# A change to a kernel

A Trainium2 kernel in raw Bass. Each change is traced through the code before it is run; then its result is given, and at the end why.

## The inputs

From the reference program:

~~~python
kernel_name = 'mk_hybrid_d1_jaxref_r4_0a2a10'
~~~

The reference program's inputs, by name, type and shape:

~~~text
L0_attn_a_x: float32 [4, 1024, 256]
L0_attn_a_W_in: float32 [3, 256, 256]
L0_attn_a_b_in: float32 [3, 256]
L0_attn_a_params_log: float32 [3, 256]
L0_attn_a_W_mid: float32 [2, 256, 256]
L0_attn_a_b_mid: float32 [2, 256]
L0_attn_a_w1_w: float32 [256, 256]
L0_attn_a_w1_b: float32 [256]
L0_attn_a_w2_w: float32 [256, 256]
L0_attn_a_w2_b: float32 [256]
L0_attn_a_ln_g: float32 [256]
L0_attn_a_ln_b: float32 [256]
L0_attn_b_Wq: float32 [512, 256]
L0_attn_b_Wkv_down: float32 [64, 256]
L0_attn_b_Wk_up: float32 [512, 64]
L0_attn_b_Wv_up: float32 [512, 64]
L0_attn_b_Wo: float32 [256, 512]
L0_ffn_weight: float32 [256, 256]
L0_ffn_bias: float32 [256]
L0_ffn_so_conv_w: float32 [64, 4]
L0_ffn_so_conv_b: float32 [64]
L0_ffn_so_gamma: float32 [64]
L0_ffn_so_beta: float32 [64]
L0_ffn_so_lin_w: float32 [256, 64]
L0_ffn_so_lin_b: float32 [256]
L0_ffn_si_conv_w: float32 [64, 4]
L0_ffn_si_conv_b: float32 [64]
L0_ffn_si_gamma: float32 [64]
L0_ffn_si_beta: float32 [64]
L0_ffn_si_lin_w: float32 [256, 64]
L0_ffn_si_lin_b: float32 [256]
~~~

## The kernel

This version passes the check below. Parts that the changes do not touch are left out, as marked.

~~~python
import math
from contextlib import ExitStack
import concourse.bass as bass
from concourse import mybir
F32 = mybir.dt.float32
F16 = mybir.dt.float16
BF16 = mybir.dt.bfloat16
ALU = mybir.AluOpType
ACT = mybir.ActivationFunctionType
X = mybir.AxisListType.X
P = 128
ROWS = 4096
D = 256
# ... lines 14 to 16 left out
TPC = CH // P
NT = ROWS // P
BATCH = 4
TIME = ROWS // BATCH
NH = 8
HD = 64
TOPK = 32
ROUNDS = TOPK // 8
EPS = 1e-5
PI = 3.141592653589793
ROUND_MAGIC = 1.5 * 2.0 ** 23
TWO_PI_HI = 6.28125
TWO_PI_LO = 2.0 * PI - TWO_PI_HI
TAKEN = -3.0e38
M_UNIT = 64.0
SM_SCALE = HD ** -0.5
P_SHIFT = 8 * math.log(2.0) / SM_SCALE
RING = TIME // P
GROUP = 4
GROUPS = NH // 2
# ... lines 37 to 42 stand in the diff
                        so_conv_w, so_conv_b, so_gamma, so_beta, so_lin_w, so_lin_b,
                        si_conv_w, si_conv_b, si_gamma, si_beta, si_lin_w, si_lin_b, out):
    ctx = ExitStack()
    with ctx:
        def sb(name, shape, dt=F32):
            return ctx.enter_context(nc.sbuf_tensor(name, shape, dt))
        def sem(name):
            return ctx.enter_context(nc.semaphore(name))
        x_rows = x_in.rearrange("b (n p) c -> p (b n) c", p=P)
        out_rows = out.rearrange("b (n p) c -> p (b n) c", p=P)
        x = sb("x", [P, NT, D])
        rs = sb("rs", [P, NT, 2])
        ident = sb("ident", [P, P])
        ident16 = sb("ident16", [P, P], F16)
        minus_ident16 = sb("minus_ident16", [P, P], F16)
        q_store = nc.dram_tensor("q_store", [2, AHEAD, NH, HD, TIME], F16)
# ... lines 59 to 93 left out
        def carve(shape, dt=F32, parts=P):
            n = 1
            for s in shape:
                n *= s
            words = n if dt == F32 else (n + 1) // 2
            a = arena[0:parts, room[0]:room[0] + words]
            room[0] += words
            assert room[0] <= ARENA, room[0]
            if dt != F32:
                a = a.bitcast(dt)
            if len(shape) == 2:
                a = a.rearrange("p (a b) -> p a b", a=shape[0])
            if len(shape) == 3:
                a = a.rearrange("p (a b c) -> p a b c", a=shape[0], b=shape[1])
            return a
# ... lines 109 to 128 left out
        front_at = room[0]
        turned = [[carve([KB2, CH]) for _ in range(2)] for _ in range(2)]
        pa, pb = carve([KB2, CH]), carve([KB2, CH])
        ta, tb = carve([KB2, CH]), carve([KB2, CH])
        v = [carve([KB2, CH]) for _ in range(2)]
        g = v
        after_setup = room[0]
        h = [[carve([KB2, CH]) for _ in range(2)] for _ in range(2)]
        outT, outT2, y1T = carve([KB2, CH]), carve([KB2, CH]), carve([KB2, CH])
        yhat = carve([TPC, D])
        yst6, ymv = carve([TPC, 6]), carve([TPC, 2])
        yve, yrs = carve([TPC]), carve([TPC])
        room[0] = 0
        z_rows = (zrow, carve([TPC, D]))
        front_row = (zrow, arena[:, front_at:front_at + TPC * D].rearrange("p (a b) -> p a b", a=TPC))
# ... lines 144 to 150 stand in the diff
        ex = [carve([2, D]) for _ in range(2)]
        exr = [carve([2, D]) for _ in range(2)]
        sm = [carve([2]) for _ in range(2)]
        rinv = [carve([2]) for _ in range(2)]
        dd = [carve([2, D]) for _ in range(2)]
        sx = [carve([D]) for _ in range(2)]
        sxT = [carve([KB2, P]) for _ in range(2)]
        xb = [carve([D]) for _ in range(2)]
        fs = [carve([D]) for _ in range(2)]
        gs = [carve([D]) for _ in range(2)]
        ob = [carve([D]) for _ in range(2)]
        obx = [carve([D]) for _ in range(2)]
        after_ffn = room[0]
        room[0] = after_rows
        pr = carve([RING, CH])
        pr_hi = [carve([TIME // P, CH], F16) for _ in range(2)]
        pr_lo = [carve([TIME // P, CH], F16) for _ in range(2)]
# ... lines 168 to 172 left out
        kB = [carve([TIME], F16) for _ in range(2)]
        kA = [carve([TIME], F16) for _ in range(2)]
        lat = [carve([TIME // P, 1 + 2 * HD], F16) for _ in range(2)]
        mx = [carve([TPC]) for _ in range(2)]
        mx_half = [carve([TPC, 2]) for _ in range(2)]
        mx_row = [carve([TPC], F16) for _ in range(2)]
# ... lines 179 to 182 left out
        oT = [carve([NH // 2, P]) for _ in range(2)]
# ... lines 184 to 201 left out
        ps = [psum[:, i, :] for i in range(8)]
# ... lines 203 to 224 left out
        s_z = sem("s_z")
        s_zh = sem("s_z_half_chunk_pool")
        s_tps = sem("s_zT_psum")
# ... lines 228 to 230 left out
        n_p = sem("n_next_rstd")
# ... lines 232 to 311 left out
        LN_FFN1, LN_ATTN, LN_FFN2 = NCH, 2 * NCH, 3 * NCH
        ITEMS = NH * 2
        KT = TIME // P
        MX = TPC
        L_STEPS = 10
        ALL = BATCH * ITEMS
        FINALS = TIME // P
        QUERY_AT = {(0, 0): (1, 0), (1, 0): (1, 1), (4, 0): (2, 0), (5, 0): (2, 1), (7, 0): (3, 0), (8, 0): (3, 1),
                    (12, 0): (4, 0), (13, 0): (4, 1)}
        OUT_TURN_AT = {(1, 1): 0, (2, 1): 1, (3, 1): 2, (4, 1): 3, (6, 1): 4, (7, 1): 5, (13, 1): 6, (15, 1): 7}
        OUT_FINAL_AT = {(2, 0): 0, (3, 0): 1, (5, 1): 2, (6, 0): 3, (9, 0): 4, (10, 0): 5, (14, 1): 6, (0, 1): 7}
        TURN_AT = {(8, 1): (0, 0), (9, 1): (0, 1), (10, 1): (1, 0), (11, 1): (1, 1)}
        KEYS_AT = {(11, 0): 0, (12, 1): 1}
        LATENT_AT = {(14, 0): 0, (15, 0): 1}
        ROWS_AT = {(2, 4): 0, (2, 5): 1, (3, 4): 2, (3, 5): 3, (6, 4): 4, (6, 5): 5, (9, 4): 6, (9, 5): 7}
        BESIDE = (4, 3)
# ... lines 328 to 335 stand in the diff
            11: (("query", 0, 0, 7), ("latent", 0, None, 3)),
            12: (("query", 0, 1, 7),),
            13: (("query", 0, 2, 7),),
            14: (("query", 0, 3, 7), ("turn", 1, 0, 2), ("turn", 1, 1, 3)),
            15: (("keys", 1, None, 7),),
            16: (("query", 1, 0, 7), ("latent", 1, None, 3)),
            17: (("query", 1, 1, 7),),
            18: (("query", 1, 2, 7),),
            19: (("query", 1, 3, 7), ("turn", 2, 0, 2), ("turn", 2, 1, 3)),
            20: (("keys", 2, None, 7),),
            21: (("query", 2, 0, 7),),
            22: (("query", 2, 1, 7), ("latent", 2, None, 3)),
            23: (("query", 2, 2, 7),),
            24: (("query", 2, 3, 7), ("turn", 3, 0, 2), ("turn", 3, 1, 3)),
            25: (("keys", 3, None, 7),),
            26: (("query", 3, 0, 7), ("latent", 3, None, 3)),
# ... lines 352 to 355 left out
        group_of = {("ffn", 0): NCH, ("ffn", 1): NCH + 1}
        for B in range(BATCH + 1):
            for what in ((("ffn", 2 * B + 2),) if B + 1 < BATCH else ()) + (
                    (("out", 2 * B - 3),) if B > 1 else ()) + (
                    (("ffn", 2 * B + 3),) if B + 1 < BATCH else ()) + (
                    (("out", 2 * B - 2),) if B else ()) + (
                    (("out", 2 * B - 1),) if B == BATCH else ()):
                group_of[what] = NCH + len(group_of)
# ... lines 364 to 368 left out
        def over_chunks(engine, step):
            for n in range(NCH):
                step(n, n % 2, behind=n > 0, ahead1=n + 1 < NCH, ahead2=n + 2 < NCH, ahead4=n + 4 < NCH)
# ... lines 372 to 436 left out
        def _(sp):
            for dst, src in small:
                sp.dma_start(dst, src, allow_slow_non_contiguous=True).then_inc(s_w1, 16)
# ... lines 440 to 443 left out
            for dst, src in matrices:
                sp.dma_start(dst, src).then_inc(s_w2, 16)
            sp.wait_ge(s_x, 16)
            sp.dma_start(x[:, TPC:2 * TPC, :], x_rows[:, TPC:2 * TPC, :]).then_inc(s_x, 16)
            for dst, src in large:
                sp.dma_start(dst, src, allow_slow_non_contiguous=True).then_inc(s_w, 16)
# ... lines 450 to 492 left out
        def _(pool):
# ... lines 494 to 506 left out
            nc.gpsimd.tensor_scalar(minus_ident16[:, :], ident16[:, :], -1.0, 0.0, ALU.mult, ALU.add).then_inc(s_const, 1)
            for name, s in with_credit.items():
                pool.sem_inc(s, CREDIT[name])
            def rstd(n, of):
                pool.wait_ge(ln_c, n * 8 + 8)
                pool.sem_inc(s_turn, 1)
                nc.gpsimd.tensor_scalar(var_eps[:, :], mv[:, :, 1], EPS, 1.0, ALU.add, ALU.mult).then_inc(ln_p, 1)
                nc.gpsimd.tensor_scalar(neg_mean[:, :], mv[:, :, 0], -1.0, 0.0, ALU.mult, ALU.add).then_inc(ln_p, 1)
                pool.wait_ge(ln_p, n * 4 + 2)
                nc.gpsimd.tensor_tensor(rs[:, bass.ds(of * TPC, TPC), 0], var_eps[:, :],
                                        minus_half[:, 0:TPC], ALU.pow).then_inc(ln_p, 1)
                pool.wait_ge(ln_p, n * 4 + 3)
                nc.gpsimd.tensor_tensor(rs[:, bass.ds(of * TPC, TPC), 1], neg_mean[:, :],
                                        rs[:, bass.ds(of * TPC, TPC), 0], ALU.mult).then_inc(ln_p, 1)
            def turned_back(n, part):
                pool.wait_ge(l_dve, n * L_STEPS + 4)
                nc.gpsimd.tensor_tensor((pa, pb)[part], g[0], (cosT, sinT)[part], ALU.mult).then_inc(l_pool, 1)
            def turned_whole(n):
                pool.wait_ge(l_dve, n * L_STEPS + L_STEPS)
            def add_ln_bias(n):
                pool.wait_ge(s_z, n + 1)
                rows = x[:, bass.ds(n * TPC, TPC), :]
                nc.gpsimd.tensor_tensor(rows, rows, lnb.unsqueeze(1).to_broadcast([P, TPC, D]),
                                        ALU.add).then_inc(l_xb, 1)
            def rstd2(n):
# ... lines 532 to 534 left out
                nc.gpsimd.tensor_scalar(yve, ymv[:, :, 1], EPS, 1.0, ALU.add, ALU.mult).then_inc(l_r2, 1)
                pool.wait_ge(l_r2, n * 2 + 1)
                nc.gpsimd.tensor_tensor(yrs, yve, minus_half[:, 0:TPC], ALU.pow).then_inc(l_r2, 1)
            def residual(n):
# ... lines 539 to 541 left out
                nc.gpsimd.tensor_tensor(rows, rows, yhat, ALU.add).then_inc(l_x, 1)
            def next_rstd(t, group, n, part=(0, 1, 2)):
                g4 = group * 4
                tiles = bass.ds(t, n)
                if 0 in part:
                    pool.wait_ge(n_d, group + 1)
                    if not (isinstance(group, int) and group == 0):
                        pool.wait_ge(n_p, g4)
                    pool.sem_inc(s_turn, 1)
                    nc.gpsimd.tensor_tensor(nve[:, 0:n], nmv[:, tiles, 1], eps_c[:, 0:n], ALU.add).then_inc(n_p, 1)
                    nc.gpsimd.tensor_tensor(nnm[:, 0:n], nmv[:, tiles, 0], minus_one[:, 0:n],
                                            ALU.mult).then_inc(n_p, 1)
                if 1 in part:
                    pool.wait_ge(n_p, g4 + 2)
                    nc.gpsimd.tensor_tensor(rs[:, tiles, 0], nve[:, 0:n], minus_half[:, 0:n], ALU.pow).then_inc(n_p, 1)
                if 2 in part:
                    pool.wait_ge(n_p, g4 + 3)
                    nc.gpsimd.tensor_tensor(rs[:, tiles, 1], nnm[:, 0:n], rs[:, tiles, 0], ALU.mult).then_inc(n_p, 1)
            rstd(0, 0)
# ... lines 561 to 563 left out
            nc.gpsimd.tensor_tensor(scaled, scaled, gam.unsqueeze(1).to_broadcast([P, 2 * KB2, D]),
                                    ALU.mult).then_inc(s_scaled, 1)
# ... lines 566 to 568 left out
            for k in range(KB2):
                nc.gpsimd.tensor_scalar(decT[:, k, :], decT[:, k, :], decay[:, k:k + 1], 0.0,
                                        ALU.add, ALU.add).then_inc(s_decay, 1)
            rstd(1, 1)
# ... lines 573 to 578 left out
            turned_back(0, 0)
            turned_back(0, 1)
            rstd(2, 2)
            turned_whole(0)
            add_ln_bias(0)
            def lru_step(n, c, behind, ahead1, ahead2, ahead4):
                if ahead1:
                    turned_back(n + 1, 0)
                if behind:
                    rstd2(n - 1)
                if ahead1:
                    turned_back(n + 1, 1)
                    turned_whole(n + 1)
                if behind:
                    residual(n - 1)
# ... lines 594 to 603 stand in the diff
                pool.wait_ge(s_tps, turns)
                for j in (2, 3):
                    last = nc.gpsimd.tensor_scalar(dst[:, j, :], x[:, of * TPC + j, :], rs[:, of * TPC + j, 0:1],
                                                   rs[:, of * TPC + j, 1:2], ALU.mult, ALU.add)
                last.then_inc(s_zh, 1)
            over_chunks(pool, lru_step)
            rstd2(NCH - 1)
            residual(NCH - 1)
            pool.wait_ge(n_p, 4 * (NCH - 1))
            half_rows(NCH - 2, front_row[0], 2 * (LN_FFN1 + NCH - 3))
            def bn(f):
                pool.wait_ge(f_bst, (NCH + 1) * (f + 1))
                nc.gpsimd.tensor_scalar(bn_var[:, :], bmv[:, 1:2], EPS, 1.0, ALU.add, ALU.mult).then_inc(f_bn, 1)
                pool.wait_ge(f_bn, 5 * f + 1)
                nc.gpsimd.tensor_tensor(bn_tmp[:, :], bn_var[:, :], minus_half[:, 0:1], ALU.pow).then_inc(f_bn, 1)
                pool.wait_ge(f_bn, 5 * f + 2)
                nc.gpsimd.tensor_tensor(bn_scale[:, :], bn_tmp[:, :], bnp[:, 1:2], ALU.mult).then_inc(f_bn, 1)
                pool.wait_ge(f_bn, 5 * f + 3)
                nc.gpsimd.tensor_tensor(bn_var[:, :], bmv[:, 0:1], bn_scale[:, :], ALU.mult).then_inc(f_bn, 1)
                pool.wait_ge(f_bn, 5 * f + 4)
                nc.gpsimd.tensor_tensor(bn_bias[:, :], bnp[:, 2:3], bn_var[:, :], ALU.subtract).then_inc(f_bn, 1)
            def tail(f, t, p):
# ... lines 626 to 628 left out
                nc.gpsimd.tensor_tensor(dd[p][:, 1, :], ex[p][:, 1, :], exr[p][:, 1, :],
# ... lines 630 to 632 left out
                nc.gpsimd.tensor_tensor(sx[p], dd[p][:, 1, :], zf[t % Z_RING], ALU.mult).then_inc(f_s, 1)
                pool.wait_ge(f_er, T * 2 + 2 + CREDIT["f_er"])
                nc.gpsimd.tensor_tensor(dd[p][:, 0, :], ex[p][:, 0, :], exr[p][:, 0, :],
                                        ALU.subtract).then_inc(f_d, 1)
                nc.gpsimd.tensor_tensor(xb[p].unsqueeze(1), x[:, bass.ds(t, 1), :],
                                        fbias[:, :].unsqueeze(1), ALU.add).then_inc(f_xb, 1)
                pool.wait_ge(f_d, T * 2 + 2)
                pool.wait_ge(f_fs, T + 1 + CREDIT["f_fs"])
                nc.gpsimd.tensor_tensor(ob[p], fs[p], dd[p][:, 0, :], ALU.mult).then_inc(f_ob, 1)
                pool.wait_ge(f_ob, T + 1)
                pool.wait_ge(f_xb, T + 1)
                nc.gpsimd.tensor_tensor(obx[p], ob[p], xb[p], ALU.add).then_inc(f_obx, 1)
# ... lines 645 to 647 left out
                nc.gpsimd.tensor_tensor(x[:, bass.ds(t, 1), :], gs[p].unsqueeze(1), obx[p].unsqueeze(1),
                                        ALU.add).then_inc(f_x, 1)
            def rstd_of(kind, chunk):
                next_rstd(chunk * TPC, group_of[kind, chunk], TPC)
            def duplicate(G, c):
                cs = slice(c * CH, c * CH + CH)
                for odd in range(2):
                    slot, src = (2 * G + odd) % Q_RING, HD * odd
                    pool.wait_ge(a_q, query_no(G, c) * 2 + odd + 1)
                    nc.gpsimd.tensor_scalar(qA[HD - src:P - src, slot, cs], qA[src:src + HD, slot, cs], 1.0, 0.0,
                                            ALU.mult, ALU.add).then_inc(a_dup, 1)
                pool.wait_ge(a_dup, query_no(G, c) * 2 + 2)
            def ffn(f):
                bn(f)
                if f == 0:
                    for m, (rows, value) in enumerate((
                            (lat[0][:, :, 0:1], 1.0), (lat[1][:, :, 0:1], 1.0), (qB_words[HD:P, :], 0.0), (kB_words[HD:P, :], 0.0),
                            (kB[0][HD:HD + 1, :], M_UNIT), (kB[1][HD:HD + 1, :], M_UNIT))):
                        pool.wait_ge(s_prep, 4 + m)
                        nc.gpsimd.memset(rows, value).then_inc(s_prep, 1)
                    pool.wait_ge(s_prep, 4 + CLEARED)
                for t in range(NT):
# ... lines 670 to 675 stand in the diff
            ffn(0)
            def low(W, kt):
                c = W % 2
                pool.wait_ge(a_hi, W * KT + kt + 1)
                nc.gpsimd.tensor_tensor(pr_lo[c][:, kt, :], pr[:, kt, :], pr_hi[c][:, kt, :],
                                        ALU.subtract).then_inc(a_lP, 1)
            for W in range(ALL):
                B, w = W // ITEMS, W % ITEMS
                wait_from(pool, a_ops, W - 1)
                for kt in LOW_POOL:
                    low(W, kt)
                    if kt in (3, 7):
                        what, n, part = beside(W, kt // 7)
                        if what == "query":
                            pool.wait_ge(a_lP, low_done(W, kt))
                            duplicate(n, part)
                if w in STATS_AT and AHEAD <= B + 1 < BATCH:
                    rstd_of("ffn", 2 * B + 2 + STATS_AT[w])
# ... lines 694 to 697 left out
            for n in range(NCH):
# ... lines 699 to 703 left out
                pool.wait_ge(n_p, 4 * group_of["out", n] + 4)
                half_rows(n, z_rows[n % 2], 2 * (LN_FFN2 + n - 1) if n > 1 else 2 * LN_FFN2)
            ffn(1)
        @block.scalar
        def _(act):
            act.wait_ge(s_w1, N_W1)
            nc.scalar.activation(expd, prm[:, P_LOG:P_LOG + 6], ACT.Exp).then_inc(s_act0, 1)
            act.wait_ge(s_act0, 1)
            nc.scalar.activation(decay, expd[:, 0:2], ACT.Exp, scale=-1.0).then_inc(s_act0, 1)
            act.wait_ge(s_gam, 16)
            nc.scalar.activation(gam, gam, ACT.Exp).then_inc(s_gam, 1)
            act.wait_ge(s_ang, 1)
            nc.scalar.activation(trig, ang_n, ACT.Sin).then_inc(s_act0, 1)
            def z_rows_of(of, dst, rows=TPC):
                act.sem_inc(s_turn, 1)
                for j in range(rows):
                    t = of * TPC + j
                    last = nc.scalar.activation(dst[:, j:j + 1, :], x[:, bass.ds(t, 1), :], ACT.Identity,
                                                bias=rs[:, bass.ds(t, 1), 1], scale=rs[:, bass.ds(t, 1), 0])
                last.then_inc(s_z, 1)
            def zT_chunk(n, c, banks):
                for k in range(KB2):
                    act.wait_ge(s_tps, n * 2 + k + 1)
                    nc.scalar.activation(zT[c][:, k, :], ps[banks + k][:, :], ACT.Copy).then_inc(s_zT, 1)
            def lru_z(n, c):
                act.wait_ge(ln_p, n * 4 + 4)
                if not (isinstance(n, int) and n == 0):
                    act.wait_ge(s_tps, n * 2)
# ... lines 732 to 744 left out
            def put(n, dsts, cols):
                act.wait_ge(s_pe0, n + 1)
                src = ps[4 + n % 2][:, 0:cols]
                if len(dsts[0].shape) == 3:
                    src = src.rearrange("p (h d) -> p h d", d=HD)
                for dst in dsts:
                    last = nc.scalar.activation(dst, src, ACT.Copy)
# ... lines 752 to 768 left out
            def lru_step(n, c, behind, ahead1, ahead2, ahead4):
# ... lines 770 to 776 left out
                for m in range(KB2):
                    act.wait_ge(l_ops, n * 2 + m + 1)
                    nc.scalar.activation(outT[:, m, :], ps[4 + m][:, :], ACT.Identity,
                                         bias=obias[:, m:m + 1]).then_inc(l_o, 1)
                    nc.scalar.activation(outT2[:, m, :], ps[4 + m][:, :], ACT.Identity,
                                         bias=obias2[:, m:m + 1]).then_inc(l_o, 1)
# ... lines 783 to 786 left out
                for m in range(KB2):
                    act.wait_ge(l_y1ps, n * 2 + m + 1)
                    nc.scalar.activation(y1T[:, m, :], ps[6 + m][:, :], ACT.Gelu,
                                         bias=prm[:, W1B + m:W1B + m + 1]).then_inc(l_y1, 1)
                if n >= NCH - 2:
                    front_rows(2 * (n - NCH + 2) + 1)
            def front_rows(m):
                act.wait_ge(n_p, 4 * m + 4)
                act.wait_ge(s_tps, 2 * (LN_FFN1 + m - 1) if m > 1 else 2 * LN_FFN1)
# ... lines 796 to 804 left out
            for m in range(5, NCH):
                zT_chunk(LN_FFN1 + m, m % 2, 2 * (m % 2))
                if m + 1 < NCH:
                    front_rows(m + 1)
            def z_tile(t, dst):
                return nc.scalar.activation(dst.unsqueeze(1), x[:, bass.ds(t, 1), :], ACT.Identity,
                                            bias=rs[:, bass.ds(t, 1), 1], scale=rs[:, bass.ds(t, 1), 0])
            def ffn_z(f, t):
                T = t + f * NT
                wait_from(act, f_s, T - Z_RING + 1)
                z_tile(t, zf[t % Z_RING]).then_inc(f_z, 1)
            def ffn_zT(f, t, p):
                T = t + f * NT
                act.wait_ge(f_tps, T + 1)
                nc.scalar.activation(zfT[p], ps[0][:, 0:D].rearrange("p (k c) -> p k c", k=KB2),
                                     ACT.Copy).then_inc(f_zT, 1)
# ... lines 821 to 827 stand in the diff
                if not (isinstance(T, int) and T < 2):
                    act.wait_ge(f_d, T * 2 - 2)
                    act.wait_ge(f_ri, T - 1)
                for i in range(2):
                    act.wait_ge(f_k[i], T * 8 + 1)
# ... lines 833 to 839 stand in the diff
                for i in (1, 0):
                    act.wait_ge(f_k[i], T * 8 + 8)
                    nc.scalar.activation(exr[p][:, i, :], wk[p][:, i, 1, :], ACT.Exp,
                                         bias=nm[p][:, i:i + 1]).then_inc(f_er, 1)
            def ffn_gs(f, t, p):
                T = t + f * NT
                act.wait_ge(f_gps, T + 1)
                nc.scalar.activation(gs[p], ps[6][:, 0:D], ACT.Copy, scale=rinv[p][:, 1:2]).then_inc(f_gs, 1)
            def ffn_fs(f, t, p):
                T = t + f * NT
                act.wait_ge(f_ri, T + 1)
                act.wait_ge(f_fps, T + 1)
                nc.scalar.activation(fs[p], ps[5][:, 0:D], ACT.Copy, scale=rinv[p][:, 0:1]).then_inc(f_fs, 1)
            def ffn_sT(f, t, p):
                T = t + f * NT
                act.wait_ge(f_sps, T + 1)
                nc.scalar.activation(sxT[p], ps[4][:, 0:D].rearrange("p (k c) -> p k c", k=KB2),
                                     ACT.Copy).then_inc(f_sT, 1)
            def gelu(at, cols):
                return nc.scalar.activation(xcT[:, at:at + cols], xcT[:, at:at + cols], ACT.Gelu,
                                            bias=bn_bias[:, 0:1], scale=bn_scale[:, 0:1])
            def ffn(f):
                base = LN_FFN2 if f else LN_FFN1
                if f:
                    ready = [4 * group_of["out", n] + 4 for n in range(NCH)]
                    act.wait_ge(n_p, ready[1])
                    for c in range(2):
                        z_rows_of(c, z_rows[c], 2)
                    zT_chunk(base, 0, 0)
                    for n in range(NCH - 2):
                        c = n % 2
                        act.wait_ge(n_p, ready[n + 2])
                        z_rows_of(n + 2, z_rows[c], 2)
                        zT_chunk(n + (base + 1), 1 - c, 2 * (1 - c))
                    zT_chunk(base + NCH - 1, 1, 2)
                for p in range(2):
                    ffn_z(f, p)
                    ffn_zT(f, p, p)
                act.wait_ge(f_bn, 5 * (f + 1))
                act.wait_ge(f_xc, NCH * (f + 1))
                for t in range(2):
                    gelu(t * P, P).then_inc(f_g01, 1)
# ... lines 882 to 889 stand in the diff
                    ffn_z(f, t + 2)
                    ffn_rest(f, t, q)
                    if f == 0:
                        head_first(t)
                    ffn_zT(f, t + 2, q)
# ... lines 895 to 901 stand in the diff
                ffn_rest(f, NT - 2, 0)
                ffn_exp(f, NT - 1, 1)
                ffn_sT(f, NT - 2, 0)
                ffn_fs(f, NT - 2, 0)
                ffn_gs(f, NT - 2, 0)
                ffn_rest(f, NT - 1, 1)
                ffn_sT(f, NT - 1, 1)
                ffn_fs(f, NT - 1, 1)
                ffn_gs(f, NT - 1, 1)
            def attn_row(B, r):
                c, j = r // TPC, r % TPC
                t = (B * 2 + c) * TPC + j
                if j == 0:
                    act.wait_ge(n_p, 4 * group_of["ffn", B * 2 + c] + 4)
                last = nc.scalar.activation(z_rows[c][:, j, :], x[:, t, :], ACT.Identity,
                                            bias=rs[:, t, 1:2], scale=rs[:, t, 0:1])
                if j == TPC - 1:
                    last.then_inc(s_z, 1)
            def turned(B, c, k, bank):
                n = LN_ATTN + B * 2 + c
                act.wait_ge(s_tps, n * 2 + k + 1)
# ... lines 923 to 942 left out
            def max_scaled(W):
                act.wait_ge(a_mw, W + 1)
                wait_from(act, a_qm, 16 * (W - 1))
                nc.scalar.activation(mx_row[W % 2], mx[W % 2], ACT.Copy, scale=-1.0 / M_UNIT,
                                     bias=P_SHIFT / M_UNIT).then_inc(a_cv, 1)
            def exps(W, kt):
# ... lines 949 to 951 left out
                nc.scalar.activation(pr[:, kt, :], ps[6 + kt % 2][:, :], ACT.Exp, scale=SM_SCALE).then_inc(a_P, 1)
# ... lines 953 to 958 left out
            def head_first(t):
                for what, k, part, bank in HEAD_AT.get(t - 1, ()):
# ... lines 961 to 971 left out
                        n = k * GROUPS + part
                        if k > 1 and part == 0:
                            act.wait_ge(s_qst[k - 2], 2 * GROUPS * 16)
                        act.wait_ge(h_qps, n + 1)
                        nc.scalar.activation(staged[n % (2 * GROUPS)][:, 0, :], ps[bank][:, :],
                                             ACT.Copy).then_inc(h_qhi, 1)
            def head_second(t):
                for what, k, part, bank in HEAD_AT.get(t - 1, ()):
                    B, c = k // 2, k % 2
                    if what == "keys":
                        act.wait_ge(h_kmps, k + 1)
                        nc.scalar.activation(kA[B][HD:P, c * CH:c * CH + CH], ps[bank][HD:P, :],
                                             ACT.Copy).then_inc(a_kl, 1)
                    if what == "query":
                        n = k * GROUPS + part
# ... lines 987 to 994 stand in the diff
            for W in range(ALL):
                B, w = W // ITEMS, W % ITEMS
                for kt in range(KT):
                    exps(W, kt)
                    if kt:
                        high(W, kt - 1)
                    if kt in (2, 3, 6, 7):
                        what, n, part = beside(W, kt // 6)
                        bank = BESIDE[kt // 6]
                        if what == "query":
                            query(n, part, kt % 2 if kt < 6 else kt - 6, bank)
                        if kt in (2, 6):
                            if what == "out_turn":
                                out_turned(n, bank)
                            if what == "turn":
# ... lines 1010 to 1016 left out
                    if (w, kt) in ROWS_AT and AHEAD <= B + 1 < BATCH:
                        attn_row(B + 1, ROWS_AT[w, kt])
# ... lines 1019 to 1021 left out
            ffn(1)
        @block.vector
        def _(dve):
# ... lines 1025 to 1032 left out
            link(nc.vector.tensor_scalar(ang[:, 2:4], expd[:, 2:4], PI / 2, None, ALU.add))
            link(nc.vector.tensor_scalar(ang_n, ang, 1.0 / (2 * PI), ROUND_MAGIC, ALU.mult, ALU.add))
            link(nc.vector.tensor_scalar(ang_n, ang_n, ROUND_MAGIC, None, ALU.subtract))
            link(nc.vector.scalar_tensor_tensor(out=ang, in0=ang_n, scalar=-TWO_PI_HI, in1=ang,
                                                op0=ALU.mult, op1=ALU.add))
            link(nc.vector.scalar_tensor_tensor(out=ang, in0=ang_n, scalar=-TWO_PI_LO, in1=ang,
                                                op0=ALU.mult, op1=ALU.add))
            nc.vector.tensor_scalar(ang_n, ang, -3.1415925, 3.1415925, ALU.max, ALU.min).then_inc(s_ang, 1)
            for q in range(4):
                link(nc.vector.tensor_tensor(gbias[:, q:q + 1], prm[:, B_IN + q:B_IN + q + 1],
                                             expd[:, 4 + q % 2:5 + q % 2], ALU.mult))
            link(nc.vector.tensor_tensor(obias, prm[:, B_IN + 4:B_IN + 6], prm[:, B_MID:B_MID + 2], ALU.add))
            link(nc.vector.tensor_tensor(obias, obias, prm[:, B_MID + 2:B_MID + 4], ALU.subtract))
            link(nc.vector.tensor_tensor(obias2, obias, prm[:, W2B:W2B + 2], ALU.add))
# ... lines 1047 to 1081 left out
            link(nc.vector.tensor_tensor(norm, trig[:, 0:2], trig[:, 0:2], ALU.mult))
            link(nc.vector.tensor_tensor(ang[:, 0:2], trig[:, 2:4], trig[:, 2:4], ALU.mult))
            link(nc.vector.tensor_tensor(norm, norm, ang[:, 0:2], ALU.add))
            link(nc.vector.tensor_scalar(norm, norm, -0.5, 1.5, ALU.mult, ALU.add))
            for k in range(KB2):
                link(nc.vector.tensor_tensor(cosT[:, k, 0:1], trig[:, 2 + k:3 + k], norm[:, k:k + 1], ALU.mult))
                link(nc.vector.tensor_tensor(sinT[:, k, 0:1], trig[:, k:k + 1], norm[:, k:k + 1], ALU.mult))
            m = 1
            while m < CH:
# ... lines 1091 to 1093 left out
                for k in range(KB2):
                    cm, sm_ = cosT[:, k, m - 1:m], sinT[:, k, m - 1:m]
                    c0, s0 = cosT[:, k, 0:m], sinT[:, k, 0:m]
                    nc.vector.tensor_scalar(ta[:, k, 0:m], s0, sm_, None, ALU.mult).then_inc(s_chain, 1)
                    nc.vector.tensor_scalar(tb[:, k, 0:m], c0, sm_, None, ALU.mult).then_inc(s_chain, 1)
                steps[0] += 4
                dve.wait_ge(s_chain, steps[0])
                for k in range(KB2):
                    cm, sm_ = cosT[:, k, m - 1:m], sinT[:, k, m - 1:m]
                    c0, s0 = cosT[:, k, 0:m], sinT[:, k, 0:m]
                    nc.vector.scalar_tensor_tensor(out=cosT[:, k, m:2 * m], in0=c0, scalar=cm, in1=ta[:, k, 0:m],
                                                   op0=ALU.mult, op1=ALU.subtract).then_inc(s_chain, 1)
                    nc.vector.scalar_tensor_tensor(out=sinT[:, k, m:2 * m], in0=s0, scalar=cm, in1=tb[:, k, 0:m],
                                                   op0=ALU.mult, op1=ALU.add).then_inc(s_chain, 1)
# ... lines 1108 to 1111 left out
            def turned_in(n, qs):
                wait_from(dve, l_dve, (n - 1) * L_STEPS + 2)
                for q in qs:
                    e, m = q // 2, q % 2
                    dve.wait_ge(l_ups, n * 4 + q + 1)
                    for part, table in enumerate((cosT, sinT)):
                        nc.vector.scalar_tensor_tensor(out=turned[e][part][:, m, :], in0=ps[u_bank(n, q)][:, :],
                                                       scalar=gbias[:, q:q + 1], in1=table[:, m, :],
                                                       op0=ALU.add, op1=ALU.mult).then_inc(l_u, 1)
            def sums(n):
                dve.wait_ge(l_u, n * 8 + 8)
                wait_from(dve, l_dve, n * L_STEPS)
                nc.vector.tensor_tensor(v[0], turned[0][0], turned[1][1], ALU.add).then_inc(l_dve, 1)
                nc.vector.tensor_tensor(v[1], turned[1][0], turned[0][1], ALU.subtract).then_inc(l_dve, 1)
            def scan(n, c, e):
                base = n * L_STEPS
                dve.wait_ge(l_dve, base + 1 + e)
                for k in range(KB2):
                    first = 0.0 if c == 0 else h[0][e][:, k, CH - 1:CH]
                    nc.vector.tensor_tensor_scan(g[e][:, k, :], decT[:, k, :], v[e][:, k, :], first,
                                                 ALU.mult, ALU.add).then_inc(l_dve, 1)
            def turned_back(n, c):
# ... lines 1134 to 1136 left out
                nc.vector.tensor_tensor(ta, g[1], sinT, ALU.mult).then_inc(l_dve, 1)
                nc.vector.tensor_tensor(tb, g[1], cosT, ALU.mult).then_inc(l_dve, 1)
# ... lines 1139 to 1145 left out
                nc.vector.tensor_tensor(hi, pb, tb, ALU.add).then_inc(l_dve, 1)
# ... lines 1147 to 1156 left out
            def centred(n):
# ... lines 1158 to 1161 left out
                for j in range(TPC):
                    nc.vector.scalar_tensor_tensor(out=yhat[:, j, :],
                                                   in0=ps[6 + j // 2][:, D * (j % 2):D * (j % 2) + D],
                                                   scalar=ymv[:, j, 0:1], in1=lng,
                                                   op0=ALU.subtract, op1=ALU.mult).then_inc(l_yc, 1)
# ... lines 1167 to 1189 left out
            def conv_matrix():
                dve.wait_ge(s_prep, 4)
                for k, i in ((0, 0), (0, 1), (1, 0), (1, 1)):
                    link(nc.vector.tensor_reduce(conv[:, k, i * QUAD:i * QUAD + QUAD],
                                                 cvs[:, k, i, :].rearrange("p (g f) -> p g f", f=4), X, ALU.add))
                dve.sem_inc(s_dve_conv, 1)
            def features(f, n):
                dve.wait_ge(f_xc_ps, f * NCH + n + 1)
                nc.vector.tensor_scalar(xcT[:, n * CH:n * CH + CH], ps[xc_bank(f, n)][:, :], bnp[:, 0:1], None,
                                        ALU.add).then_inc(f_xc, 1)
                dve.wait_ge(f_xc, f * NCH + n + 1)
                nc.vector.bn_stats(bst[:, n:n + 1, :], xcT[:, n * CH:n * CH + CH]).then_inc(f_bst, 1)
            def lru_step(n, c, behind, ahead1, ahead2, ahead4):
# ... lines 1203 to 1219 left out
                if ahead4:
# ... lines 1221 to 1226 left out
                    next_stats((n - 1) * TPC, (n - 1) * TPC, n - 1, TPC)
                if n == 3:
                    conv_matrix()
                if n == 4:
                    bias_row(0, 0)
                    bias_row(32, 0)
                if n == 5:
                    bias_row(64, 1)
                if n >= NCH - 2:
                    features(0, 2 * (n - NCH + 2))
            over_chunks(dve, lru_step)
            stats2(NCH - 1)
            centred(NCH - 1)
            features(0, 3)
            features(0, 4)
# ... lines 1242 to 1254 stand in the diff
            def topk_first(f, t, p):
                T = t + f * NT
                if not (isinstance(T, int) and T < 2):
                    dve.wait_ge(f_er, T * 2 - 2 + CREDIT["f_er"])
                dve.wait_ge(f_lg, T + 1)
                dve.sem_inc(s_turn, 1)
                topk_round(f, t, p, 0)
                topk_round(f, t, p, 1)
            def topk_rest(f, t, p):
                topk_round(f, t, p, 2)
                topk_round(f, t, p, 3)
            def over_sums(f, t, p):
                T = t + f * NT
                if not (isinstance(T, int) and T < 2):
                    dve.wait_ge(f_gs, T - 1 + CREDIT["f_gs"])
# ... lines 1270 to 1272 left out
            def ffn(f):
# ... lines 1274 to 1286 left out
            def stats_of(kind, chunk, part=(0, 1, 2)):
                group = group_of[kind, chunk]
# ... lines 1289 to 1305 left out
            def final(J, bank):
                dve.wait_ge(a_fm, J + 1)
                nc.vector.tensor_tensor(x[:, J, :], x[:, J, :], ps[bank][:, 0:D], ALU.add).then_inc(a_fx, 1)
# ... lines 1309 to 1323 left out
            def normalise(W):
# ... lines 1325 to 1329 left out
                nc.vector.tensor_tensor(o_sb[B % 2][:, c * TPC:c * TPC + TPC, hh * HD:hh * HD + HD],
                                        o[:, :, 1:1 + HD],
                                        rden.unsqueeze(2).to_broadcast([P, TPC, HD]), ALU.mult).then_inc(a_O, 1)
# ... lines 1333 to 1337 left out
            def head(t):
                if t in HEAD_STATS_AT:
                    chunk = HEAD_STATS_AT[t]
                    dve.wait_ge(f_x, chunk * TPC + TPC + CREDIT["f_x"])
                    stats_of("ffn", chunk)
            ffn(0)
# ... lines 1344 to 1347 left out
            for W in range(ALL):
                B, w = W // ITEMS, W % ITEMS
                for kt in range(KT):
# ... lines 1351 to 1354 left out
                    if kt == 5 and w in STATS_AT and AHEAD <= B + 1 < BATCH:
                        chunk = 2 * B + 2 + STATS_AT[w]
                        dve.wait_ge(f_x, chunk * TPC + TPC + CREDIT["f_x"])
                        stats_of("ffn", chunk)
# ... lines 1359 to 1376 left out
            ffn(1)
        @block.tensor
        def _(pe):
            mm = nc.tensor.matmul
            def transposes(n, rows, banks):
                pe.wait_ge(s_z, n + 1)
                for k in range(KB2):
# ... lines 1384 to 1386 left out
                    last.then_inc(s_tps, 1)
# ... lines 1388 to 1413 left out
            def lru_step(n, c, behind, ahead1, ahead2, ahead4):
# ... lines 1415 to 1490 left out
            for a in range(NH // 2):
                o = bank_for(8 + a)
                pe.wait_ge(s_ev0, 5 + a)
                for r in (0, HD):
                    last = mm(o[r:r + HD, 0:D], wv_n[r:r + HD, a, :], woT[r:r + HD, a, :], start=True, stop=True)
                last.then_inc(s_pe0, 1)
            for k in range(KB2):
                for odd in range(2):
                    o = bank_for(12 + 2 * k + odd)
                    for a in range(NH // 2):
                        rows = slice(HD * odd, HD * odd + HD)
                        last = mm(o[:, a * HD:a * HD + HD], wq_n[rows, a, k * P:k * P + P], wk_n[rows, a, :],
                                  start=True, stop=True)
                    last.then_inc(s_pe0, 1)
            lru_u(1, 1, (2, 3))
# ... lines 1506 to 1514 stand in the diff
                if not (isinstance(T, int) and T == 0):
                    pe.wait_ge(f_zT, T + 0)
                z = zf[t % Z_RING]
                for k in range(KB2):
                    last = nc.tensor.transpose(ps[0][:, k * P:k * P + P], z[:, k * P:k * P + P], ident[:, :])
                last.then_inc(f_tps, 1)
            def ffn_logits(f, t, p):
                T = t + f * NT
                if not (isinstance(T, int) and T == 0):
                    pe.wait_ge(f_lg, T + 0)
                mm(ps[1][:, :], bias_ones[:, :], bias_rows[:, :], start=True, stop=False)
                if t < 2:
                    pe.wait_ge(f_g01, 2 * f + t + 1)
                else:
                    pe.wait_ge(f_xa_all, NCH * f + t // TPC + 1)
                mm(ps[1][:, :], xcT[:, t * P:t * P + P], lin[:, :], start=False, stop=True).then_inc(f_lps, 1)
# ... lines 1531 to 1548 left out
            def ffn(f):
                if f == 0:
                    for n in range(4, NCH):
                        front_turn(n)
                        feature_chunk(0, n - 1)
                    feature_chunk(0, NCH - 1)
                else:
                    for n in range(2):
                        pe.wait_ge(s_zh, 3 + n)
                        transposes(LN_FFN2 + n, z_rows[n], 2 * n)
                    for n in range(NCH):
                        feature_chunk(1, n)
                        if n + 2 < NCH:
                            pe.wait_ge(s_zh, 5 + n)
                            transposes(LN_FFN2 + n + 2, z_rows[n % 2], 2 * (n % 2))
                for p in range(2):
                    ffn_z_turned(f, p, p)
                for p in range(2):
# ... lines 1567 to 1574 stand in the diff
                    if f == 0:
                        head_first(t)
            read = [None, None]
            head_read = {}
            def turn(B, c, k, bank):
                n = LN_ATTN + B * 2 + c
                pe.wait_ge(s_z, n + 1)
                for j in range(TPC):
                    last = nc.tensor.transpose(ps[bank][:, j * P:j * P + P], z_rows[c][:, j, k * P:k * P + P],
                                               ident[:, :])
                last.then_inc(s_tps, 1)
            def keys(B, c, bank, k):
                if k == 0:
                    pe.wait_ge(s_zT, (LN_ATTN + B * 2 + c) * 2 + 2)
                last = mm(ps[bank][:, :], WdT[:, k, :], zT[c][:, k, :], start=k == 0, stop=k == KB2 - 1)
                if k:
                    last.then_inc(a_kps, 1)
            def query(G, c, bank, k):
                if k == 0:
                    pe.wait_ge(s_zT, (LN_ATTN + G // GROUPS * 2 + c) * 2 + 2)
# ... lines 1595 to 1619 left out
            def slot_work(W, slot, half):
# ... lines 1621 to 1639 left out
                if what == "turn" and half == 0:
                    turn(n, part[0], part[1], bank)
                    read[slot] = (s_zT, (LN_ATTN + n * 2 + part[0]) * 2 + part[1] + 1)
# ... lines 1643 to 1683 left out
            def head_first(t):
                for what, k, part, bank in HEAD_AT.get(t, ()):
# ... lines 1686 to 1688 left out
                    if what == "turn":
                        turn(B, c, part, bank)
                        head_read[bank] = (s_zT, (LN_ATTN + k) * 2 + part + 1)
# ... lines 1692 to 1706 left out
            def head_second(t):
                for what, k, part, bank in HEAD_AT.get(t - 1, ()):
# ... lines 1709 to 1725 left out
            ffn(0)
# ... lines 1727 to 1758 left out
            ffn(1)
# ... lines 1760 to 1781 left out
~~~

## The check

Each version is built for the chip and then run in the instruction-level simulator with its race detector on. The run must end, and the outputs must be finite and agree with the reference within bounds. A version can fail by a data race, a semaphore race, a deadlock, NaN or inf, wrong values, a read of memory that it has not written, or a refusal by the build. The simulator fills memory that was never written with NaN and refuses most reads of bytes that still belong to an earlier tile.

## Change 1, to the kernel above

~~~diff
--- before.py
+++ after.py
@@ -37,6 +37,7 @@
 Q_RING = 4
 Z_RING = 4
 AHEAD = 2
+LG_RING = 3
 B_IN, P_LOG, B_MID, W1B, W2B = 0, 6, 12, 16, 18
 def hybrid_block_kernel(nc, x_in, W_in, b_in, params_log, W_mid, b_mid, w1_w, w1_b, w2_w, w2_b,
                         ln_g, ln_b, Wq, Wkv_down, Wk_up, Wv_up, Wo, f_weight, f_bias,
@@ -144,7 +145,7 @@
         after_rows = room[0]
         zf = [carve([D]) for _ in range(Z_RING)]
         zfT = [carve([KB2, P]) for _ in range(2)]
-        lg = [carve([2, D]) for _ in range(2)]
+        lg = [carve([2, D]) for _ in range(LG_RING)]
         wk = [carve([2, 2, D]) for _ in range(2)]
         m8 = [carve([2, ROUNDS, 8]) for _ in range(2)]
         nm = [carve([2]) for _ in range(2)]
@@ -328,8 +329,8 @@
         HALVES = 2 * TPC
         MAX_BANKS = 3
         HEAD_STATS_AT = {6: 0, 10: 1, 14: 2, 18: 3}
-        HEAD_ROWS_AT = {8: (0, 1), 9: (2, 3), 12: (4,), 13: (5,), 14: (6, 7), 16: (8,), 17: (9,), 18: (10,), 19: (11,),
-                        21: (12,), 22: (13,), 23: (14,), 24: (15,)}
+        HEAD_ROWS_AT = {7: (0, 1), 8: (2, 3), 11: (4,), 12: (5,), 13: (6, 7), 15: (8,), 16: (9,), 17: (10,), 18: (11,),
+                        20: (12,), 21: (13,), 22: (14,), 23: (15,)}
         HEAD_AT = {
             9: (("turn", 0, 0, 2), ("turn", 0, 1, 3)),
             10: (("keys", 0, None, 7),),
@@ -594,10 +595,10 @@
                 if n == 0:
                     add_ln_bias(1)
                     rstd(3, 3)
+                if ahead4:
+                    rstd(n + 4, n + 4)
                 if ahead2:
                     add_ln_bias(n + 2)
-                if ahead4:
-                    rstd(n + 4, n + 4)
                 if behind:
                     next_rstd((n - 1) * TPC, n - 1, TPC)
             def half_rows(of, dst, turns):
@@ -670,6 +671,18 @@
                     tail(f, t, t % 2)
                     if f == 0 and t in HEAD_STATS_AT:
                         rstd_of("ffn", HEAD_STATS_AT[t])
+                    if f == 0:
+                        head_rows(t)
+            def head_rows(t):
+                for r in HEAD_ROWS_AT.get(t, ()):
+                    k, j = r // TPC, r % TPC
+                    if j == 0:
+                        pool.wait_ge(n_p, 4 * group_of["ffn", k] + 4)
+                        pool.wait_ge(s_tps, 2 * (LN_ATTN + max(0, k - 1)) if k != 1 else 2 * LN_ATTN)
+                    last = nc.gpsimd.tensor_scalar(z_rows[k % 2][:, j, :], x[:, r, :], rs[:, r, 0:1], rs[:, r, 1:2],
+                                                   ALU.mult, ALU.add)
+                    if j == TPC - 1:
+                        last.then_inc(s_z, 1)
             next_rstd((NCH - 1) * TPC, NCH - 1, TPC)
             pool.wait_ge(n_p, 4 * NCH)
             half_rows(NCH - 1, front_row[1], 2 * (LN_FFN1 + NCH - 2))
@@ -821,7 +834,7 @@
             def ffn_logits(f, t, p):
                 T = t + f * NT
                 act.wait_ge(f_lps, T + 1)
-                nc.scalar.activation(lg[p], ps[1][:, :].rearrange("p (k c) -> p k c", k=2),
+                nc.scalar.activation(lg[t % LG_RING], ps[1][:, :].rearrange("p (k c) -> p k c", k=2),
                                      ACT.Copy).then_inc(f_lg, 1)
             def ffn_exp(f, t, p):
                 T = t + f * NT
@@ -833,7 +846,7 @@
                 nc.scalar.activation(nm[p], m8[p][:, :, 0, 0], ACT.Copy, scale=-1.0).then_inc(f_nm, 1)
                 act.wait_ge(f_nm, T + 1)
                 for i in range(2):
-                    nc.scalar.activation(ex[p][:, i, :], lg[p][:, i, :], ACT.Exp, bias=nm[p][:, i:i + 1],
+                    nc.scalar.activation(ex[p][:, i, :], lg[t % LG_RING][:, i, :], ACT.Exp, bias=nm[p][:, i:i + 1],
                                          accum_out=sm[p][:, i:i + 1]).then_inc(f_e, 1)
             def ffn_rest(f, t, p):
                 T = t + f * NT
@@ -882,8 +895,8 @@
                 gelu(2 * P, CH - 2 * P).then_inc(f_xa_all, 1)
                 for n in range(1, NCH):
                     gelu(n * CH, CH).then_inc(f_xa_all, 1)
-                    if n in (1, 3):
-                        ffn_logits(f, n // 2, n // 2)
+                    if n in (1, 3, 5):
+                        ffn_logits(f, n // 2, 0)
                 ffn_exp(f, 0, 0)
                 for t in range(NT - 2):
                     q = t % 2
@@ -895,7 +908,8 @@
                     ffn_exp(f, t + 1, 1 - q)
                     ffn_sT(f, t, q)
                     ffn_fs(f, t, q)
-                    ffn_logits(f, t + 2, q)
+                    if t + 3 < NT:
+                        ffn_logits(f, t + 3, 1 - q)
                     if f == 0:
                         head_second(t)
                     ffn_gs(f, t, q)
@@ -987,8 +1001,6 @@
                         act.wait_ge(h_qmps, n + 1)
                         nc.scalar.activation(staged[n % (2 * GROUPS)][:, 1, :], ps[bank][:, :],
                                              ACT.Copy).then_inc(h_qlo, 1)
-                for r in HEAD_ROWS_AT.get(t, ()):
-                    attn_row(r // (2 * TPC), r % (2 * TPC))
             ffn(0)
             max_scaled(0)
             act.wait_ge(f_x, NT + CREDIT["f_x"])
@@ -1242,13 +1254,13 @@
             def topk_round(f, t, p, r):
                 T = t + f * NT
                 for i in range(2):
-                    src = lg[p][:, i, :] if r == 0 else wk[p][:, i, (r - 1) % 2, :]
+                    src = lg[t % LG_RING][:, i, :] if r == 0 else wk[p][:, i, (r - 1) % 2, :]
                     if r:
                         dve.wait_ge(f_k[i], T * 8 + 2 * r)
                         dve.sem_inc(s_turn, 1)
                     nc.vector.max(m8[p][:, i, r, :], src).then_inc(f_k[i], 1)
                 for i in range(2):
-                    src = lg[p][:, i, :] if r == 0 else wk[p][:, i, (r - 1) % 2, :]
+                    src = lg[t % LG_RING][:, i, :] if r == 0 else wk[p][:, i, (r - 1) % 2, :]
                     dve.wait_ge(f_k[i], T * 8 + 2 * r + 1)
                     dve.sem_inc(s_turn, 1)
                     nc.vector.match_replace(wk[p][:, i, r % 2, :], m8[p][:, i, r, :], src, TAKEN).then_inc(f_k[i], 1)
@@ -1506,9 +1518,6 @@
             pe.wait_ge(s_ev0, 16)
             pe.wait_ge(s_par, 2)
             over_chunks(pe, lru_step)
-            def ffn_front(f, t, p):
-                ffn_z_turned(f, t, p)
-                ffn_logits(f, t, p)
             def ffn_z_turned(f, t, p):
                 T = t + f * NT
                 pe.wait_ge(f_z, T + 1)
@@ -1567,8 +1576,12 @@
                     ffn_logits(f, p, p)
                 for t in range(NT):
                     ffn_full(f, t, t % 2)
+                    if t == 0:
+                        ffn_logits(f, 2, 0)
                     if t + 2 < NT:
-                        ffn_front(f, t + 2, t % 2)
+                        ffn_z_turned(f, t + 2, t % 2)
+                    if t + 3 < NT:
+                        ffn_logits(f, t + 3, 1 - t % 2)
                     if f == 0:
                         head_second(t)
                     ffn_in(f, t, t % 2)
~~~

### Trace

1. Hunks in order.
 - `LG_RING = 3` is added, and `lg` grows from 2 to 3 tiles of [2, D].
 - `HEAD_ROWS_AT` moves one tile earlier.
 - The Pool `lru_step` puts `rstd(n + 4, n + 4)` before `add_ln_bias(n + 2)`.
 - Pool gains `head_rows`, which writes `z_rows`, waits on `n_p` and `s_tps`, and increments `s_z`.
 - ACT `ffn_logits` and `ffn_exp` index `lg[t % LG_RING]`. The prologue copies three logits and the loop copies t+3.
 - ACT `head_second` loses its `attn_row` calls.
 - DVE `topk_round` reads the ring of three.
 - PE drops `ffn_front`, issues logits(2) after `ffn_full(0)`, then logits(t+3) after `ffn_z_turned(t+2)`. This touches bank `ps[1]`, `f_lps` and `f_lg`.

2. Space. `lg` grows by 512 words. Do FFN tiles now reach buffers that `ffn(0)` fills for attention, such as `kA`, `kB` and `lat`? FFN words from `after_rows` are: zf 1024, zfT 512, lg 1536, wk 2048, m8 128, nm 4, ex 1024, exr 1024, sm 4, rinv 4, dd 1024, then seven pairs of 512 (sx, sxT, xb, fs, gs, ob, obx) 3584. The sum is 11916. The attention carve restarts at `after_rows` with pr 4096, pr_hi 4096 and pr_lo 4096, which is 12288 words, all before `kB`. Since 11916 < 12288, the live head buffers stay clear by 372 words. The attention set is also larger than the FFN set, so the `ARENA` assertion sees no new maximum here. `pr` itself is reached after `act.wait_ge(f_x, NT + CREDIT["f_x"])`.

3. Pool reorder. Can `rstd(n+4)` stall for something that `add_ln_bias(n+2)` provides? It waits `ln_c` at (n+4)*8+8, from DVE statistics over chunk n+4, whereas the bias add touches chunk n+2. At n=0 the order becomes add(1), rstd(3), rstd(4), add(2). The `s_z` wait of n+3 depends on ACT `lru_z(n+2)`, which needs `ln_p` 4(n+2)+4, already produced. The DVE lines inside `ahead4` are partly left out. `rstd(4)` rewriting `neg_mean` behind `rstd(3)`'s last read was not protected by the add either, since s_z 3 implies only ln_p 12. This is write-after-read on Pool itself, which still has to be ordered; likely `rstd(4)`'s own `ln_c` wait does it, through DVE. No printed line makes a cycle.

4. `head_rows` data. Does `rs` exist before each row? `HEAD_STATS_AT` has chunk 0 at t=6, 1 at 10, 2 at 14 and 3 at 18. Rows start at 7, 11, 15 and 20. In Pool's loop `rstd_of` precedes `head_rows`, and groups 8 to 11 give waits of n_p 36, 40, 44 and 48. `next_rstd` completes each group with its fourth increment, so the wait at j==0 closes the read of `rs`. The x rows come from Pool's `f_x`; DVE waits for that before the statistics and Pool then waits `n_d`, so they are ordered too. `tensor_scalar` with fp32 [P,1] scalars in SBUF is the form `half_rows` uses, with no PSUM operand.

5. `head_rows` reuse. With NCH = 8, LN_ATTN = 16. For k=0 and k=1 the wait is s_tps 32, so every front transpose is finished. For k=2 it is 34, after chunk 0's two transposes, and it writes `z_rows[0]`. For k=3 it is 36, after chunk 1's, and it writes `z_rows[1]`. Each slot's last reader is covered. The arena words under `z_rows[1]` belonged to the LRU phase, whose readers finished before Pool's `f_bst` and `f_er` waits.

6. `s_z` with two producers. Can a PE wait be met by the wrong engine? Pool's first increment follows s_tps 32, so PE had already waited s_z 16, the last ACT front increment. Pool alone supplies 17 to 20. ACT's next `attn_row` increment is for B=2, after its `turned` waits in the head have seen chunk 3's `s_tps`. Every change of producer is ordered. One increment on row j=3 covers rows 0 to 2, because each Q7 core executes in order and completion joins all eight cores.

7. Deadlock around the head. PE turns chunk 0 at t=9, after `ffn_in(9)`, and needs rows 0 to 3: Pool t=7 and 8. Tail(8) needs nothing from PE past its iteration 8. Chunk 1 is turned at 14 (rows through 13), chunk 2 at 19 (through 18), chunk 3 at 24 (through 23). In the other direction, Pool t=15 needs the turn of PE t=9, and Pool t=20 needs that of PE t=14. All dependencies point backward.

8. Ring of `lg`. ACT iteration t writes slot (t+3)%3 = t%3, which is tile t's slot. DVE round 0 of tile t reads it, as does ACT `ffn_exp(t)`. `ffn_rest(t)` in the same iteration waited `f_k[i]` T*8+8 for both i, past both DVE reads, and ACT's own read in `ffn_exp(t)` is covered by the later `f_nm` wait in `ffn_exp(t+1)`. For t=0 slot 0 is rewritten by tile 3; for t=15 slot 0 by tile 18; for t=28 slot 1 by tile 31. `ffn_exp` uses the same `t % LG_RING`, as do both `src` lines in DVE, so no reader is left on the old index. Each pass restarts at slot 0, after all earlier top-k work.

9. Logits count. ACT copies 0, 1, 2 and then 3 to 31 for t=0 to 28, a total of 32. PE issues 0, 1, 2, then 3 to 31. At f=1, tile 0 waits f_lg 32, which equals the total.

10. Prologue deadlock. ACT at n=5 waits f_lps 3 before any `ffn_exp`. PE reaches logits(2) after `ffn_full(0)`. Does `ffn_full` need softmax results? Its body is left out. ACT `ffn_zT(t+2)` rewrites `zfT[p]` with only the `f_tps` wait printed, and `ffn_z_turned(t+2)` follows `ffn_full(t)`, which fits `ffn_full` being the reader of `zfT` and producer of `ps[5]`. That input is ready before the gelus. Logits(2) then waits f_lg 2 (ACT n=3) and f_xa_all 1 (issued before n=1). It is placed before `ffn_z_turned(2)`, whose f_z 3 comes only from ACT's loop, so that cycle is avoided.

11. Steady state. PE logits(t+3) waits f_lg T+3, produced in ACT iteration t-1 after sT and fs of tile t-1, whose PE work was in iteration t-1. In iteration t, ACT's sT(t) may need PE `ffn_in(t)` behind logits(t+3), but that logits already has its count. `ps[1]` is rewritten only after the copy of the previous tile. At t=15, logits(18) waits f_xa_all 5, reached in the prologue.

12. The removed ACT calls took `n_p` waits with them. Later `attn_row` for B=2 has its own `n_p` wait, and DVE `final` writes x through a chain passing PE's `s_z` wait.

13. The riskiest access is the `lg` slot overwrite, closed against DVE's reads by `act.wait_ge(f_k[i], T * 8 + 8)` in `ffn_rest`. The remaining doubt is the hidden body of `ffn_full` in the new prologue order, which would give a hang if it needed softmax output. The printed lines favour a clean run.

Verdict before the run: it passes the check (chance of passing: 86 in 100).

### Result

The version passed the check. It also gave the right result on a Trainium2 chip.

## Why change 1 passed

A near version deadlocked:

~~~text
DeadlockException: Deadlock detected!
simulate(): machine quiescent with 9 timeline(s) still parked — deadlock:
  Core 0: ACT waits for PE, PE waits for ACT.
  The program has branches, so an instruction said to be still to come may never run.
  Core 0: ACT is stuck at I-3481 (Activation, kernel.py:837): f_logits_psum (Sem153) is 2 and must be >= 3. PE I-15459 (Matmult, kernel.py:1539) would add 1, but comes 4 instructions after I-15453, where PE is stuck; 61 more instructions would add to it.
[cut]
~~~

From that version to this one:

~~~diff
--- before.py
+++ after.py
@@ -1577,8 +1577,8 @@
                 for t in range(NT):
                     ffn_full(f, t, t % 2)
+                    if t == 0:
+                        ffn_logits(f, 2, 0)
                     if t + 2 < NT:
                         ffn_z_turned(f, t + 2, t % 2)
-                    if t == 0:
-                        ffn_logits(f, 2, 0)
                     if t + 3 < NT:
                         ffn_logits(f, t + 3, 1 - t % 2)
~~~

The easiest place to break was the new third logits copy before the ACT loop. `if n in (1, 3, 5)` makes ACT wait `f_lps` 3 before its first `ffn_exp`. At that point ACT has only issued `ffn_z` for tiles 0 and 1, so `f_z` stands at 2. Tile 2's `ffn_z` comes only inside the loop.

PE supplies the third `f_lps` through `if t == 0: ffn_logits(f, 2, 0)`. This stands before `ffn_z_turned(f, t + 2, t % 2)`, whose first wait needs `f_z` 3. The matmul needs only `f_lg` 2 (ACT at n=3) and `f_xa_all` 1, both issued before ACT parks.

The near version swaps these two calls. Its message shows ACT stuck with `f_logits_psum` at 2, needing 3. PE I-15459 would add 1 but comes 4 instructions after I-15453, where PE is stuck. The message does not name PE's semaphore; it is likely `f_z`, because the swapped `ffn_z_turned` is the only difference. That closes the cycle of ACT and PE.

The rule comes from the code and the message: an in-order queue must issue what frees its peer before waiting on what the peer does afterwards. Against DVE's reads, slot reuse is held by `act.wait_ge(f_k[i], T * 8 + 8)`; against ACT's own read in `ffn_exp(t)`, by the `f_nm` wait in `ffn_exp(t+1)`.

The trace in hindsight. The forecast was right. Step 10 decided it: it named the order before `ffn_z_turned(2)` and "f_z 3 comes only from ACT's loop", the very cycle of the near version. The counts recompute: 11916 against 12288 words, 32 logits copies, `s_tps` 32, 32, 34, 36 and `n_p` 36 to 48.

Several closings rested on unprinted lines: the body of `ffn_full` in step 10, the LRU readers' end under `z_rows[1]` in step 5, the DVE lines under `ahead4` in step 3 and the chain before `final` in step 12. The pass settles for the simulator the doubt whether `ffn_full(0)` needs softmax output; the right result on the chip is a separate run that agrees.

To carry over. When a prologue on one in-order engine is made one item deeper, write out both engines' first trips and check that the extra item is issued by the peer before any wait on something the first engine produces only in its loop.
